# A change to a kernel

A Trainium2 kernel in raw Bass for eight cores. Each change is traced through the code before it is run; then its result is given, and at the end why.

## The inputs

From the reference program:

~~~python
kernel_name = 'mk_seq_postln_d1_jaxref_1024_95b335'
~~~

The reference program's inputs, by name, type and shape, before any split over the cores:

~~~text
L0_attn_x: float32 [2, 8192, 1024]
L0_attn_W_in: float32 [1024, 1024]
L0_attn_b_in: float32 [1024]
L0_attn_log_A: float32 [16, 64]
L0_attn_B_p: float32 [16, 64]
L0_attn_C_p: float32 [16, 64]
L0_attn_W_out: float32 [1024, 1024]
L0_attn_b_out: float32 [1024]
L0_attn_gamma: float32 [1024]
L0_attn_beta: float32 [1024]
L0_ffn_W_fc: float32 [4096, 1024]
L0_ffn_b_fc: float32 [4096]
L0_ffn_A_fc: float32 [16, 1024]
L0_ffn_B_fc: float32 [4096, 16]
L0_ffn_W_proj: float32 [1024, 4096]
L0_ffn_b_proj: float32 [1024]
L0_ffn_A_proj: float32 [16, 4096]
L0_ffn_B_proj: float32 [1024, 16]
~~~

## The kernel

This version passes the check below. Parts that the changes do not touch are left out, as marked.

~~~python
import contextlib
import numpy as np
import ml_dtypes
import concourse.bass as bass
import concourse.mybir as mybir
from concourse.bass_utils import run_bass_kernel_spmd
F32 = mybir.dt.float32
BF16 = mybir.dt.bfloat16
AF = mybir.ActivationFunctionType
ALU = mybir.AluOpType
AX = mybir.AxisListType.X
NCORES = 8
B, S, D = 2, 8192, 1024
TPC = B * S // NCORES
HALO = 512
NCH = D // 128
TT = 512
NT = TPC // TT
NB = TPC // 128
FF = 4096
NFCH = FF // 128
EPS = 1e-5
MAGIC = float(np.float32(1.5 * 2.0 ** 23))
C_BIN, C_LOGA, C_BP, C_CP = 0, 8, 16, 24
FCORD = [0, 4, 2, 6, 1, 5, 3, 7]
GPOS = {q: p for p, q in enumerate(FCORD)}
def gslot(m):
    return 4 * GPOS[m // 4] + m % 4
NDIR, NHALF = 6, 8
EORD = [8, 9, 10, 11, 12, 13, 14, 15, 6, 7]
PLACES = [6, 7, 0, 1, 3, 10, 11, 8, 9, 2, 5, 4, 6, 7, 10, 11, 8, 9, 5, 4]
AGAIN = {12 + n: (s, PLACES[:n].count(s)) for n, s in enumerate(PLACES)}
PORD = [(7, 1), (6, 4), (5, 1), (4, 4), (3, 0), (1, 1), (2, 4), (0, 0)]
def build_nc():
    nc = bass.Bass("TRN2", target_bir_lowering=False, dynamic_dma_scratch_size=2048)
    dt = lambda n, shp, dty, kind: nc.dram_tensor(n, shp, dty, kind=kind).ap()
    xTt = dt("xTt", [NT + 1, 128, 4096], F32, "ExternalInput")
    xtok = dt("xtok", [NB, 128, D], F32, "ExternalInput")
    winE = dt("winE", [128, 8, D], F32, "ExternalInput")
    woutT = dt("woutT", [128, 8, D], F32, "ExternalInput")
# ... lines 41 to 54 left out
    yout = dt("yout", [TPC, D], F32, "ExternalOutput")
    aspill = dt("aspill", [NB, 128, D], F32, "Internal")
    ospill = dt("ospill", [NB, 128, D], F32, "Internal")
    es = contextlib.ExitStack()
    with es:
        sb = lambda n, shp, dty: es.enter_context(nc.sbuf_tensor(n, shp, dty))
        sm = lambda n: es.enter_context(nc.semaphore(n))
        addr = lambda h: nc.lookup_mloc(h).addr
        gat = lambda n, shp, dty, h, off=0: nc.alloc_sbuf_tensor_at(n, shp, dty, offset=addr(h) + off)
        wfc = [sb(f"wfc{i}", [128, 2, 8, 512], BF16) for i in range(4)]
        wpj = [sb(f"wpj{i}", [128, 2, 4, D], BF16) for i in range(4)]
        ybuf = [sb(f"ybuf{i}", [128, NCH, TT], BF16) for i in range(NT)]
        G = sb("G", [128, NFCH, TT], BF16)
        lnr = [sb(f"lnr{i}", [128, D], F32) for i in range(4)]
        srb = sb("srb", [128, 2, TT], F32)
        la = sb("la", [128, 2 * D], BF16)
        lb = sb("lb", [128, 2 * D], BF16)
        idb = sb("idb", [128, 128], BF16)
        sv = sb("sv", [128, 65], F32)
        decay = sb("decay", [128, 8], F32)
        cb = sb("cb", [128, 8], F32)
        cbb = sb("cbb", [128, 8], F32)
        samax = sb("samax", [128, 34], F32)
        smx = sb("smx", [128, 2], F32)
        sscal = sb("sscal", [128, 4], F32)
        carry = sb("carry", [128, 8], F32)
        nhalf = sb("nhalf", [128, 1], F32)
        mag = sb("mag", [128, 1], F32)
        veps = sb("veps", [128, 3], F32)
        st6 = sb("st6", [128, 2, 6], F32)
        st6f = sb("st6f", [128, 2, 6], F32)
        mv1 = sb("mv1", [128, NB, 2], F32)
        sum2 = sb("sum2", [128, NB], F32)
        nmu2 = sb("nmu2", [128, NB], F32)
        ssq2 = sb("ssq2", [128, NB], F32)
        mv3 = sb("mv3", [128, NB, 2], F32)
        rs1 = sb("rs1", [128, NB], F32)
        rs2 = sb("rs2", [128, NB], F32)
        nb2 = sb("nb2", [128, NB], F32)
        rs3 = sb("rs3", [128, NB], F32)
        rawq = [gat(f"rawq{q}", [128, 4096], F32, wfc[q]) for q in range(4)]
        rawq += [gat("rawq4", [128, 4096], F32, G), gat("rawq5", [128, 4096], F32, G, 16384)]
        rawq += [gat("rawq6", [128, 4096], F32, wpj[0]), gat("rawq7", [128, 4096], F32, wpj[2])]
        rawp = [gat(f"rawp{s}", [128, 4, D], F32, wpj[s]) for s in range(4)]
        assert addr(ybuf[3]) == addr(ybuf[2]) + 8192
        rawp.append(gat("rawp4", [128, 4, D], F32, ybuf[2]))
        rre = [gat(f"rre{i}", [128, D], F32, wpj[3], 4096 * i) for i in range(4)]
        rre += [gat("rre4", [128, D], F32, ybuf[0]), gat("rre5", [128, D], F32, srb), lnr[2], lnr[3]]
        rre += [gat(f"rre{8 + i}", [128, D], F32, ybuf[2 + i // 2], 4096 * (i % 2)) for i in range(4)]
        win = gat("win", [128, 8, NCH, 128], BF16, wpj[0])
        wout = gat("wout", [128, NCH, D], BF16, wpj[1])
        xr = [gat("xr0", [128, NCH, TT], BF16, wpj[2]), gat("xr1", [128, NCH, TT], BF16, wpj[2], 8192),
              gat("xr2", [128, NCH, TT], BF16, G)]
        gbc = gat("gbc", [128, D], F32, wpj[3])
        bbc = gat("bbc", [128, D], F32, wpj[3], 4096)
        bsp = gat("bsp", [128, D], BF16, wpj[3], 8192)
        idf = gat("idf", [128, 128], F32, wpj[3], 10240)
        onb = gat("onb", [128, 128], BF16, wpj[3], 10752)
        ub = gat("ub", [128, 4, TT], BF16, la)
        gbc2 = gat("gbc2", [128, D], F32, la)
        bbc2 = gat("bbc2", [128, D], F32, lb)
        zbf = [gat("zbf0", [128, 2, D], BF16, wpj[3], 12288), gat("zbf1", [128, 2, D], BF16, srb)]
        o0 = gat("o0", [128, D], F32, ybuf[0])
        araw = gat("araw", [128, D], F32, srb)
        bpb = gat("bpb", [128, D], F32, ybuf[0], 4096)
        bt = gat("bt", [128, D], BF16, lnr[1])
        pF = es.enter_context(nc.psum_tensor("pF", [128, 2048], F32))
        pO = [es.enter_context(nc.psum_tensor(f"pO{i}", [128, D], F32)) for i in range(2)]
# ... lines 123 to 125 left out
        pH = lambda h: pF[:, 512 * h:512 * h + 512]
        pR = lambda b: pF[:, 1024:2048] if b == 2 else pO[b if b < 2 else (b - 3) % 2]
        pE = pF[:, 0:D]
        d_const = sm("d_const")
        d_bout = sm("d_bout")
        d_idb = sm("d_idb")
# ... lines 132 to 151 left out
        c_cb = sm("c_cb")
        c_nh = sm("c_nh")
        c_la = sm("c_la")
        f_full = sm("f_full")
# ... lines 156 to 160 left out
        r_free = sm("r_free")
        k_full = sm("k_full")
        k_free = sm("k_free")
        h_full = sm("h_full")
        h_free = sm("h_free")
        t_full = sm("t_full")
        t_free = sm("t_free")
        s_scan = sm("s_scan")
        s_carry = sm("s_carry")
        s_yc = sm("s_yc")
        s_amax = sm("s_amax")
        s_mx = sm("s_mx")
        s_mxt = sm("s_mxt")
        s_scal = sm("s_scal")
        s_la = sm("s_la")
        s_p1 = sm("s_p1")
        l_xb = sm("l_xb")
        l_st1 = sm("l_st1")
        l_mv1 = sm("l_mv1")
        l_ve1 = sm("l_ve1")
        l_ve2 = sm("l_ve2")
        l_pw2 = sm("l_pw2")
        l_rs1 = sm("l_rs1")
        l_t = sm("l_t")
        l_add = sm("l_add")
        l_mu2 = sm("l_mu2")
        l_sq2 = sm("l_sq2")
        l_rs2 = sm("l_rs2")
        l_zb = sm("l_zb")
        e_a = sm("e_a")
        e_st = sm("e_st")
        e_mv = sm("e_mv")
        e_ve = sm("e_ve")
        e_z = sm("e_z")
        e_rs = sm("e_rs")
        e_out = sm("e_out")
        col = lambda base, c: sv[:, base + c:base + c + 1]
        WG = 8 * (NT + 1)
        fcg = lambda t, p: WG + 32 * t + p
        XSLOT = [1, 0, 2, 1, 0]
        C_BFC, C_HM = 32, 64
        qdst = lambda q: wfc[q % 4][:, q // 4, :, :]
        OCT = {0: (0, 0), 1: (1, 0), 2: (2, 0), 3: (0, 1), 4: (1, 1), 5: (2, 1), 6: (3, 0), 7: (3, 1)}
        pdst = lambda i: wpj[OCT[i // 4][0]][:, OCT[i // 4][1], i % 4, :]
        def praw(i):
            o = i // 4
            if o < 3:
                return rawp[o][:, i % 4, :]
            return rre[AGAIN[i][0]][:]
        HALVES = [13, 16, 19, 21, 24, 26, 31, 33, 36, 38]
        XS = [0, 1, 0, 1, 4, 5, 0, 1] + [2, 3] * 4
        xs_no = lambda b: XS[b]
        xs_nth = lambda b: XS[:b].count(XS[b])
        xs_prev = lambda b: max(c for c in range(b) if XS[c] == XS[b])
        xplace = lnr + [gat(f"x{4 + i}", [128, D], F32, ybuf[2], 4096 * i) for i in range(2)]
        xsl = lambda b: xplace[XS[b]]
        AS = [0, 1, 2, 3] + [0, 1] * 6
        as_nth = lambda b: AS[:b].count(AS[b])
        aplace = lnr[:2] + [gat(f"a{2 + i}", [128, D], F32, ybuf[3], 4096 * i) for i in range(2)]
        asl = lambda b: aplace[AS[b]]
        esl = lambda j: lnr[2 + j % 2]
        osl = lambda b: esl(EORD.index(b)) if b < NHALF else o0
        zsl = lambda b: zbf[b // NHALF][:, b % 2, :]
        fold_end = {q: 4 * p + 4 for p, q in enumerate(FCORD)}
        with nc.Block() as block:
            @block.sync
            def _(q):
                q.dma_start(out=sv[:], in_=cvec).then_inc(d_const, 16)
                q.wait_ge(c_nh, 1)
                for p in (0, 32, 64):
                    q.dma_start(out=lnr[0][p:p + 1, :], in_=bout).then_inc(d_bout, 16)
                def load_q(n):
                    q.dma_start(out=rawq[n][:], in_=wfcQ[n]).then_inc(d_q[n], 16)
                def load_x(b):
                    if xs_nth(b):
                        q.wait_ge(d_sp[xs_no(b)], 16 * xs_nth(b))
                        q.wait_ge(l_zb, xs_prev(b) + 1)
                    elif b in (4, 5):
                        q.wait_ge(e_full, 8)
                    q.dma_start(out=xsl(b)[:], in_=xtok[b]).then_inc(d_xb[xs_no(b)], 16)
                def spill(b):
                    q.wait_ge(l_add, b + 1)
                    q.dma_start(out=aspill[b], in_=xsl(b)[:]).then_inc(d_sp[xs_no(b)], 16)
                def spill_o(b):
                    j = EORD.index(b)
                    q.wait_ge(e_free, 2 * j + 2)
                    q.dma_start(out=ospill[b], in_=esl(j)[:]).then_inc(d_os[j % 2], 16)
                def load_o(b):
                    j = EORD.index(b)
                    q.wait_ge(d_os[j % 2], 16 * (j // 2 + 1))
                    if b > NHALF:
                        q.wait_ge(l_add, b)
                    q.dma_start(out=o0[:], in_=ospill[b]).then_inc(d_o, 16)
                def load_p(n):
# ... lines 255 to 260 left out
                    elif s == 4:
# ... lines 262 to 264 left out
                        q.wait_ge(l_zb, 6)
                    else:
                        q.wait_ge(k_free, fold_end[6])
                    q.dma_start(out=rawp[s][:].rearrange("p c n -> p (c n)"), in_=wpjP[o]).then_inc(d_p[o], 16)
                def load_again(i):
                    place, nth = AGAIN[i]
                    if nth:
                        prev = max(c for c in AGAIN if c < i and AGAIN[c][0] == place)
                        q.wait_ge(h_free, 2 * prev + 2)
                    elif place >= 8:
                        q.wait_ge(s_amax, 30)
                    q.dma_start(out=praw(i), in_=wpjP[i // 4][:, (i % 4) * D:(i % 4 + 1) * D]
                                ).then_inc(d_re[place], 16)
                def load_a(b):
                    if b in (2, 3):
                        q.wait_ge(h_free, 2 * (25 + b))
                    elif b >= 2:
                        q.wait_ge(d_out[AS[b]], 16 * as_nth(b))
                    if b >= NHALF:
                        q.wait_ge(d_sp[xs_no(b)], 16 * (xs_nth(b) + 1))
                    q.dma_start(out=asl(b)[:], in_=aspill[b]).then_inc(d_a[AS[b]], 16)
                def store(b):
                    q.wait_ge(e_out, b + 1)
                    q.dma_start(out=yout[128 * b:128 * b + 128, :], in_=asl(b)[:]).then_inc(d_out[AS[b]], 16)
# ... lines 289 to 306 left out
                load_q(4)
                q.wait_ge(f_full, WG)
                load_q(6)
                load_q(7)
                spill_o(8)
                q.wait_ge(s_carry, WG)
                q.wait_ge(s_yc, 32)
                q.dma_start(out=araw[:], in_=afc4).then_inc(d_la, 16)
# ... lines 315 to 341 left out
                load_p(4)
                q.wait_ge(l_add, NHALF)
                load_again(12)
                load_again(13)
# ... lines 346 to 406 left out
                spill(15)
                for b in range(8, NB - 1):
                    store(b)
                    if b + 2 < NB:
                        load_a(b + 2)
                for h in range(2):
                    q.wait_ge(e_out, NB + h)
                    q.dma_start(out=yout[128 * NB - 128:128 * NB, 512 * h:512 * h + 512],
                                in_=asl(NB - 1)[:, 512 * h:512 * h + 512]).then_inc(d_out[1], 16)
                q.wait_ge(d_out[0], 16 * 7)
                q.wait_ge(d_out[1], 16 * 8)
                q.wait_ge(d_out[2], 16)
                q.wait_ge(d_out[3], 16)
            @block.gpsimd
            def _(g):
                def load_tile(n):
                    x = xr[XSLOT[n + 1]]
                    g.dma_start(out=x[:].rearrange("p c n -> p (c n)"), in_=xTt[n + 1]).then_inc(d_x[XSLOT[n + 1]], 16)
                def load_win(i):
                    e = slice(i, i + 1) if i < 2 else slice(2 * i - 2, 2 * i)
                    g.dma_start(out=win[:, e, :, :].rearrange("p e c n -> p e (c n)"),
                                in_=winE[:, e, :]).then_inc(d_win[i], 16)
                load_win(0)
                load_tile(-1)
                for i in range(1, 5):
                    load_win(i)
                g.memset(nhalf[:], -0.5)
                g.memset(lnr[0][:], 0.0).then_inc(c_nh, 1)
                load_tile(0)
                load_tile(1)
                g.wait_ge(d_bout, 48)
                g.memset(bsp[96:128, :], 0.0).then_inc(c_b, 1)
                g.wait_ge(c_b, 1)
                g.tensor_copy(bt[:], lnr[0][:]).then_inc(c_b, 1)
                g.wait_ge(c_b, 2)
                g.tensor_copy(bsp[0:32, :], lnr[0][0:32, :]).then_inc(c_b, 1)
                g.wait_ge(c_b, 3)
                g.tensor_tensor(lnr[0][:], lnr[0][:], bt[:], ALU.subtract).then_inc(c_b, 1)
                g.wait_ge(c_b, 4)
                g.tensor_copy(bsp[32:64, :], lnr[0][32:64, :]).then_inc(c_b, 1)
                g.wait_ge(c_b, 5)
                g.tensor_copy(bt[64:96, :], lnr[0][64:96, :]).then_inc(c_b, 1)
                g.wait_ge(c_b, 6)
                g.tensor_tensor(bsp[64:96, :], lnr[0][64:96, :], bt[64:96, :], ALU.subtract).then_inc(c_bsp, 1)
                g.wait_ge(c_bsp, 1)
                g.wait_ge(f_full, 8)
                load_tile(2)
                g.wait_ge(f_full, 16)
                load_tile(3)
                g.dma_start(out=wout[:], in_=woutT).then_inc(d_wout, 16)
                g.dma_start(out=lb[:], in_=bfc4).then_inc(d_lb, 16)
                def add_beta(b):
                    g.wait_ge(d_xb[xs_no(b)], 16 * (xs_nth(b) + 1))
                    g.tensor_tensor(xsl(b)[:], xsl(b)[:], (bbc if b < NHALF else bbc2)[:],
                                    ALU.add).then_inc(l_xb, 1)
                def rstd1(b):
                    g.wait_ge(l_mv1, b + 1)
                    if b:
                        g.wait_ge(l_rs1, b)
                    g.tensor_scalar(veps[:, 0:1], mv1[:, b, 1:2], EPS, None, ALU.add).then_inc(l_ve1, 1)
                    g.wait_ge(l_ve1, b + 1)
                    g.tensor_tensor(rs1[:, b:b + 1], veps[:, 0:1], nhalf[:], ALU.pow).then_inc(l_rs1, 1)
                def rstd2(b):
                    g.wait_ge(l_sq2, b + 1)
                    if b:
                        g.wait_ge(l_pw2, b)
                    g.tensor_scalar(veps[:, 1:2], ssq2[:, b:b + 1], 1.0 / D, EPS, ALU.mult,
                                    op1=ALU.add).then_inc(l_ve2, 1)
                    g.wait_ge(l_ve2, b + 1)
                    g.tensor_tensor(rs2[:, b:b + 1], veps[:, 1:2], nhalf[:], ALU.pow).then_inc(l_pw2, 1)
                    g.wait_ge(l_pw2, b + 1)
                    g.tensor_tensor(nb2[:, b:b + 1], nmu2[:, b:b + 1], rs2[:, b:b + 1], ALU.mult).then_inc(l_rs2, 1)
                def rstd3(b):
                    g.wait_ge(e_mv, b + 1)
                    if b:
                        g.wait_ge(e_rs, b)
                    g.tensor_scalar(veps[:, 2:3], mv3[:, b, 1:2], EPS, None, ALU.add).then_inc(e_ve, 1)
                    g.wait_ge(e_ve, b + 1)
                    g.tensor_tensor(rs3[:, b:b + 1], veps[:, 2:3], nhalf[:], ALU.pow).then_inc(e_rs, 1)
                def zb(b):
                    a = asl(b)
                    g.wait_ge(d_a[AS[b]], 16 * (as_nth(b) + 1))
                    g.tensor_scalar(a[:], a[:], rs2[:, b:b + 1], nb2[:, b:b + 1], ALU.mult,
                                    op1=ALU.add).then_inc(e_z, 1)
                    g.wait_ge(e_z, b + 1)
                    g.tensor_tensor(a[:], a[:], bpb[:], ALU.add).then_inc(e_a, 1)
                g.wait_ge(d_gb, 32)
                add_beta(0)
                add_beta(1)
                rstd1(0)
                g.wait_ge(s_scan, WG)
                g.memset(la[:], 0.0).then_inc(c_la, 1)
                rstd2(0)
                rstd1(1)
                add_beta(2)
                rstd2(1)
                rstd1(2)
# ... lines 504 to 557 left out
                rstd2(15)
                for b in range(8, NB):
                    rstd3(b)
                    if b + 2 < NB:
                        zb(b + 2)
            @block.tensor
            def _(t):
                def w_in(n):
                    xs = xr[XSLOT[n + 1]]
                    t.wait_ge(d_x[XSLOT[n + 1]], 16 if n < 2 else 32)
                    for e in range(NCH):
                        k0 = 8 * (n + 1) + e
                        if n < 0 and (e < 2 or e % 2 == 0):
                            t.wait_ge(d_win[e if e < 2 else e // 2 + 1], 16)
                        if k0 >= 3:
                            t.wait_ge(f_free, k0 - 2)
# ... lines 574 to 577 left out
                def w_out(b):
                    if b % 4 == 0:
                        t.wait_ge(s_yc, 8 * (b // 4) + 8)
                    if b == 0:
                        t.wait_ge(d_wout, 16)
                        t.wait_ge(c_bsp, 1)
                        t.wait_ge(d_idb, 48)
                    po = pO[b % 2] if b < NDIR else pE
                    if 2 <= b < NDIR:
                        t.wait_ge(l_add, b - 1)
                    if b == EORD[0]:
                        t.wait_ge(f_free, WG)
                    for h in range(2):
                        if b in EORD[1:]:
# ... lines 592 to 603 left out
                def trans(b):
                    t.wait_ge(l_zb, b + 1)
                    if b:
                        t.wait_ge(t_free, b)
                    for c in range(NCH):
                        mm = t.transpose(pT[:, 128 * c:128 * c + 128], zsl(b)[:, 128 * c:128 * c + 128], idb[:])
                    mm.then_inc(t_full, 1)
                def maxima(w):
                    t.wait_ge(s_mx, w + 1)
                    if w == 0:
                        t.wait_ge(f_free, WG)
                    else:
                        t.wait_ge(k_free, 32)
                    t.transpose(pM[w], smx[:, w:w + 1].broadcast_to([128, 128]), idf[:]).then_inc(s_mxt, 1)
                def fold_fc(n):
                    q, j = FCORD[n // 4], n % 4
                    if n < 2:
                        t.wait_ge(l_add, n + 5)
                    else:
                        t.wait_ge(k_free, n - 1)
                    for h in range(2):
                        c = D * (q // 4) + 128 * (2 * j + h)
                        mm = t.matmul(pO[n % 2][:, 512 * h:512 * h + 512], la[:, c:c + 128],
                                      lb[:, 512 * (q % 4):512 * (q % 4) + 512], start=True, stop=True)
                    mm.then_inc(k_full, 1)
                def fold_pj(i, h):
                    if i == 0:
                        t.wait_ge(f_free, fcg(1, 0))
                    else:
                        t.wait_ge(h_free, 2 * i + h - 1)
                    t.matmul(pH(h), la[:, 128 * (i % 16):128 * (i % 16) + 128],
                             lb[:, D * (i // 16) + 512 * h:D * (i // 16) + 512 * h + 512],
                             start=True, stop=True).then_inc(h_full, 1)
                def fc_group(tt, pos, m):
# ... lines 638 to 646 left out
                    elif pos == 0 and m < 3 and tt == 1:
                        t.wait_ge(h_free, 2 * NFCH)
                        if m == 2:
                            t.wait_ge(r_free, 3)
                    else:
                        t.wait_ge(f_free, n - 2)
                    for k in range(NCH):
# ... lines 654 to 656 left out
                def fc(tt, pos):
                    for m in range(4):
                        fc_group(tt, pos, m)
                def r_wait(b):
                    if b < 2:
                        t.wait_ge(k_free, 31 + b)
                    elif b == 2:
                        t.wait_ge(f_free, fcg(1, 0))
                        t.wait_ge(t_free, NHALF)
                    elif b < 5:
                        t.wait_ge(r_free, b - 2)
                    else:
                        t.wait_ge(r_free, b - 1)
                def proj_mm(b, h, m, first, last):
                    return t.matmul(pR(b)[:, 512 * h:512 * h + 512],
                                    G[:, gslot(m), 128 * (b % 4):128 * (b % 4) + 128],
                                    pdst(m)[:, 512 * h:512 * h + 512], start=first, stop=last)
                def proj(b):
                    r_wait(b)
                    for n in range(NFCH):
                        m = 4 * FCORD[n // 4] + n % 4
                        if b % 4 == 0:
                            t.wait_ge(f_free, fcg(b // 4, n + 1))
                        for h in range(2):
                            mm = proj_mm(b, h, m, n == 0, n == NFCH - 1)
                    mm.then_inc(r_full, 1)
                def proj_last(b):
                    r_wait(b)
                    for h in range(2):
                        for n in range(NFCH):
                            mm = proj_mm(b, h, 4 * FCORD[n // 4] + n % 4, n == 0, n == NFCH - 1)
                        mm.then_inc(r_full, 1)
# ... lines 689 to 704 left out
                w_out(15)
                fold_fc(0)
                fold_fc(1)
                w_out(6)
                fold_fc(2)
                fold_fc(3)
                trans(3)
                w_out(7)
                for n in range(4, 8):
                    fold_fc(n)
                trans(4)
                trans(5)
                for p in range(2, 8):
                    for m in range(4):
                        fold_fc(4 * p + m)
                        fc_group(0, p - 2, m)
                    if p in (3, 4):
# ... lines 722 to 760 left out
                for p in range(8):
                    fc(3, p)
                for b in range(12, NB - 1):
                    proj(b)
                proj_last(NB - 1)
            @block.scalar
            def _(s):
                s.wait_ge(d_const, 16)
                s.activation(decay[:], sv[:, C_LOGA:C_LOGA + 8], AF.Exp)
                s.drain()
                s.activation(decay[:], decay[:], AF.Ln, bias=np.float32(1.0))
                s.drain()
                s.activation(decay[:], decay[:], AF.Exp, scale=np.float32(-1.0)).then_inc(c_dec, 1)
                s.wait_ge(c_cb, 2)
                def evac_u(n):
                    e = n % 8
                    s.wait_ge(f_full, n + 1)
                    if n >= 4:
                        s.wait_ge(s_scan, n - 3)
                    s.activation(ub[:, n % 4, :], fb(n), AF.Identity, bias=cbb[:, e:e + 1],
                                 scale=cb[:, e:e + 1]).then_inc(f_free, 1)
                def y_cast(n):
                    s.wait_ge(s_scan, n + 1)
                    s.activation(ybuf[n // 8 - 1][:, n % 8, :], srb[:, n % 2, :], AF.Identity).then_inc(s_yc, 1)
                def e_evac(b):
                    j = EORD.index(b)
                    for h in range(2):
                        s.wait_ge(e_full, 2 * j + h + 1)
                        if h == 0 and j >= 2:
                            s.wait_ge(d_os[j % 2], 16 * (j // 2))
                        s.activation(esl(j)[:, 512 * h:512 * h + 512], pE[:, 512 * h:512 * h + 512],
                                     AF.Identity).then_inc(e_free, 1)
                def z_place(b):
                    if b in (NHALF, NHALF + 1):
                        s.wait_ge(h_free, 2 * 31)
                    elif b >= 2:
                        s.wait_ge(t_full, b - 1)
                def z_square(b):
                    s.wait_ge(l_mu2, b + 1)
                    z_place(b)
                    s.activation(zsl(b), xsl(b)[:], AF.Square, bias=nmu2[:, b:b + 1],
                                 accum_out=ssq2[:, b:b + 1]).then_inc(l_sq2, 1)
                def z_cast(b):
                    s.wait_ge(l_rs2, b + 1)
                    s.activation(zsl(b), xsl(b)[:], AF.Identity, scale=rs2[:, b:b + 1],
                                 bias=nb2[:, b:b + 1]).then_inc(l_zb, 1)
                def z_t(b):
                    s.wait_ge(t_full, b + 1)
                    s.activation(ybuf[b // 4][:, :, 128 * (b % 4):128 * (b % 4) + 128],
                                 pT.rearrange("p (c n) -> p c n", c=NCH), AF.Identity).then_inc(t_free, 1)
                def pass1_fc(pos, j):
                    v = rawq[FCORD[pos]][:, 1024 * j:1024 * j + 1024]
                    s.activation(v, v, AF.Identity, scale=sscal[:, 0:1], bias=mag[:]).then_inc(s_p1, 1)
                def pass1_pj(i):
                    o = i // 4
                    if o < 3:
                        s.wait_ge(d_p[o], 32 if o == 2 else 16)
                    else:
                        place, nth = AGAIN[i]
                        s.wait_ge(d_re[place], 16 * (nth + 1))
                    s.activation(praw(i), praw(i), AF.Identity, scale=sscal[:, 2:3], bias=mag[:]).then_inc(s_p1, 1)
                def gelu(tt, p):
                    n = fcg(tt, p)
                    q = FCORD[p // 4]
                    m = 4 * q + p % 4
                    s.wait_ge(f_full, n + 1)
                    if tt == 0 and p % 16 == 0:
                        s.wait_ge(k_free, fold_end[4 + p // 16])
                    if tt and p == 0:
                        s.wait_ge(r_full, 4 * tt)
                    s.activation(G[:, p, :], fb(n), AF.Gelu, bias=col(C_BFC, m),
                                 scale=sscal[:, 1:2]).then_inc(f_free, 1)
                for n in range(WG):
                    evac_u(n)
                    if n - 2 >= 8:
                        y_cast(n - 2)
                e_evac(8)
                y_cast(WG - 2)
                y_cast(WG - 1)
                e_evac(9)
                z_square(0)
# ... lines 842 to 893 left out
                    for k in range(4):
                        gelu(1, 4 * p + k)
                        if k == 1 and p in (1, 3, 5, 7):
                            z_square(8 + p // 2)
                        if k == 1 and p in (2, 4, 6):
                            z_cast(7 + p // 2)
                    if p in (2, 4, 6):
                        z_t(7 + p // 2)
                z_cast(11)
                z_t(11)
                for p in range(8):
                    for k in range(4):
                        gelu(2, 4 * p + k)
                        if k == 1 and p in (1, 3, 5, 7):
                            z_square(12 + p // 2)
                        if k == 1 and p in (2, 4, 6):
                            z_cast(11 + p // 2)
                    if p in (2, 4, 6):
                        z_t(11 + p // 2)
                z_cast(15)
                z_t(15)
                for p in range(32):
                    gelu(3, p)
            @block.vector
            def _(v):
                v.memset(mag[:], MAGIC)
                v.wait_ge(d_const, 16)
                v.tensor_tensor(cb[:], sv[:, C_CP:C_CP + 8], sv[:, C_BP:C_BP + 8], ALU.mult).then_inc(c_cb, 1)
                v.wait_ge(c_cb, 1)
                v.tensor_tensor(cbb[:], cb[:], sv[:, C_BIN:C_BIN + 8], ALU.mult).then_inc(c_cb, 1)
                v.wait_ge(c_dec, 1)
                def scan(n):
                    e = n % 8
                    v.wait_ge(f_free, n + 1)
                    if n >= 10:
                        v.wait_ge(s_yc, n - 9)
                    if n >= 2:
                        v.wait_ge(s_carry, n - 1)
                    v.tensor_tensor_scan(srb[:, n % 2, :], decay[:, e:e + 1].broadcast_to([128, TT]),
                                         ub[:, n % 4, :], carry[:, e:e + 1] if n >= 8 else 0.0,
                                         ALU.mult, ALU.add).then_inc(s_scan, 1)
                def keep(n):
                    e = n % 8
                    v.wait_ge(s_scan, n + 1)
                    if n < 8:
                        v.tensor_tensor(carry[:, e:e + 1], srb[:, n % 2, TT - 1:TT], col(C_HM, 0),
                                        ALU.mult).then_inc(s_carry, 1)
                    else:
                        v.tensor_copy(carry[:, e:e + 1], srb[:, n % 2, TT - 1:TT]).then_inc(s_carry, 1)
                def amax_q(q, h):
                    if h == 0:
                        v.wait_ge(d_q[q], 16)
                    v.tensor_reduce(samax[:, 2 * q + h:2 * q + h + 1], rawq[q][:, 2048 * h:2048 * h + 2048], AX,
                                    ALU.max, apply_absolute_value=True).then_inc(s_amax, 1)
                def amax_p(n, h):
                    o, s = PORD[n]
                    if h == 0:
                        v.wait_ge(d_p[o], 16)
                    v.tensor_reduce(samax[:, 16 + 2 * o + h:17 + 2 * o + h],
                                    rawp[s][:, 2 * h:2 * h + 2, :], mybir.AxisListType.XY,
                                    ALU.max, apply_absolute_value=True).then_inc(s_amax, 1)
                def amax_all(w):
                    v.wait_ge(s_amax, 16 * w + 16)
                    v.tensor_reduce(smx[:, w:w + 1], samax[:, 16 * w:16 * w + 16], AX, ALU.max).then_inc(s_mx, 1)
                def scales(w):
                    v.wait_ge(s_mxt, w + 1)
                    v.tensor_reduce(samax[:, 32 + w:33 + w], pM[w], AX, ALU.max)
                    v.drain()
                    v.reciprocal(sscal[:, 2 * w:2 * w + 1], samax[:, 32 + w:33 + w])
                    v.drain()
                    v.tensor_single_scalar(sscal[:, 2 * w + 1:2 * w + 2], samax[:, 32 + w:33 + w], 1.0 / 127.0,
                                           ALU.mult)
                    v.tensor_single_scalar(sscal[:, 2 * w:2 * w + 1], sscal[:, 2 * w:2 * w + 1], 127.0,
                                           ALU.mult).then_inc(s_scal, 1)
                    v.wait_ge(s_scal, w + 1)
                    v.wait_ge(d_la, 16 * (w + 1))
# ... lines 970 to 972 left out
                    if w == 0:
                        v.wait_ge(c_la, 1)
                        for g in range(2):
                            v.tensor_scalar(la[32 * g:32 * g + 32, D * g:D * g + D], araw[32 * g:32 * g + 32, :],
                                            r[32 * g:32 * g + 32, :], 2.0, ALU.mult, op1=ALU.mult
                                            ).then_inc(s_la, 1)
                    else:
                        for g in range(2):
                            v.tensor_scalar(la[0:64, D * g:D * g + D], araw[64 * g:64 * g + 64, :],
                                            r[64 * g:64 * g + 64, :], 2.0, ALU.mult, op1=ALU.mult
                                            ).then_inc(s_la, 1)
                def fold_fc(n):
                    q, j = FCORD[n // 4], n % 4
                    v.wait_ge(s_p1, n + 1)
                    v.wait_ge(k_full, n + 1)
                    if j:
                        v.wait_ge(k_free, 4 * (n // 4) + j // 2 + 1)
                    elif n:
                        v.wait_ge(k_free, n - 1)
                    v.scalar_tensor_tensor(qdst(q)[:, 2 * j:2 * j + 2, :].rearrange("p k n -> p (k n)"),
                                           rawq[q][:, 1024 * j:1024 * j + 1024], MAGIC, pO[n % 2][:],
                                           ALU.subtract, ALU.add).then_inc(k_free, 1)
                def fold_pj(i, h):
                    if h == 0:
                        v.wait_ge(s_p1, 32 + i + 1)
                    v.wait_ge(h_full, 2 * i + h + 1)
                    if 0 < 2 * i + h <= 24:
                        v.wait_ge(h_free, 2 * i + h)
                    elif i == 24:
                        v.wait_ge(h_free, 44)
                    v.scalar_tensor_tensor(pdst(i)[:, 512 * h:512 * h + 512], praw(i)[:, 512 * h:512 * h + 512], MAGIC,
                                           pH(h), ALU.subtract, ALU.add).then_inc(h_free, 1)
                def stats(src, st, mv, b, s_st, s_mv, base):
                    for h in range(2):
                        if h == 0 and base:
                            v.wait_ge(s_mv, base)
                        v.bn_stats(st[:, h, :], src[:, 512 * h:512 * h + 512]).then_inc(s_st, 1)
                    v.wait_ge(s_st, 2 * base + 2)
                    v.bn_aggr(mv[:, b, :], st[:].rearrange("p a n -> p (a n)")).then_inc(s_mv, 1)
                def ln_src(b):
                    return pO[b % 2] if b < NDIR else osl(b)
                def ln_stat1(b):
                    if b < NDIR:
                        v.wait_ge(w_full, b + 1)
                    elif b < NHALF:
                        v.wait_ge(e_free, 2 * EORD.index(b) + 2)
                    else:
                        v.wait_ge(d_o, 16 * (b - NHALF + 1))
                    stats(ln_src(b), st6, mv1, b, l_st1, l_mv1, b)
                def ln_gamma(b):
                    po = ln_src(b)
                    v.wait_ge(l_mv1, b + 1)
                    if b == 0:
                        v.wait_ge(d_gb, 32)
                    if b == NHALF:
                        v.wait_ge(d_gb2, 32)
                    v.scalar_tensor_tensor(po[:], po[:], mv1[:, b, 0:1], (gbc if b < NHALF else gbc2)[:],
                                           ALU.subtract, ALU.mult).then_inc(l_t, 1)
                def ln_add(b):
                    a = xsl(b)
                    v.wait_ge(l_t, b + 1)
                    v.wait_ge(l_rs1, b + 1)
                    v.wait_ge(l_xb, b + 1)
                    v.scalar_tensor_tensor(a[:], ln_src(b)[:], rs1[:, b:b + 1], a[:], ALU.mult,
                                           ALU.add, accum_out=sum2[:, b:b + 1]).then_inc(l_add, 1)
                def ln_stat2(b):
                    v.wait_ge(l_add, b + 1)
                    v.tensor_single_scalar(nmu2[:, b:b + 1], sum2[:, b:b + 1], -1.0 / D, ALU.mult).then_inc(l_mu2, 1)
                def ln(b):
                    ln_stat1(b)
                    ln_gamma(b)
                    ln_add(b)
                    ln_stat2(b)
                def final(b):
                    a = asl(b)
                    v.wait_ge(r_full, b + 1)
                    v.wait_ge(e_a, b + 1)
                    v.scalar_tensor_tensor(a[:], pR(b)[:], sscal[:, 3:4], a[:], ALU.mult,
                                           ALU.add).then_inc(r_free, 1)
                    v.wait_ge(r_free, b + 1)
                    stats(a, st6f, mv3, b, e_st, e_mv, b)
                    v.wait_ge(e_rs, b + 1)
                    v.tensor_scalar(a[:], a[:], mv3[:, b, 0:1], rs3[:, b:b + 1], ALU.subtract,
                                    op1=ALU.mult).then_inc(e_out, 1)
                def final_last(b):
                    a = asl(b)
                    v.wait_ge(e_a, b + 1)
                    v.wait_ge(e_mv, b)
                    for h in range(2):
                        c = slice(512 * h, 512 * h + 512)
                        v.wait_ge(r_full, b + 1 + h)
                        v.scalar_tensor_tensor(a[:, c], pR(b)[:, c], sscal[:, 3:4], a[:, c], ALU.mult,
                                               ALU.add).then_inc(r_free, 1)
                        v.wait_ge(r_free, b + 1 + h)
                        v.bn_stats(st6f[:, h, :], a[:, c]).then_inc(e_st, 1)
                    v.wait_ge(e_st, 2 * b + 2)
                    v.bn_aggr(mv3[:, b, :], st6f[:].rearrange("p a n -> p (a n)")).then_inc(e_mv, 1)
                    v.wait_ge(e_rs, b + 1)
                    for h in range(2):
                        c = slice(512 * h, 512 * h + 512)
                        v.tensor_scalar(a[:, c], a[:, c], mv3[:, b, 0:1], rs3[:, b:b + 1], ALU.subtract,
                                        op1=ALU.mult).then_inc(e_out, 1)
                for n in range(WG):
                    scan(n)
                    if n:
                        keep(n - 1)
                    if n in HALVES:
                        i = HALVES.index(n)
                        amax_q([0, 1, 2, 3, 5][i // 2], i % 2)
                keep(WG - 1)
                ln(0)
                amax_q(4, 0)
                amax_q(4, 1)
                ln(1)
                for q in (6, 7):
                    amax_q(q, 0)
                    amax_q(q, 1)
                amax_all(0)
                ln(2)
                scales(0)
                ln(3)
                ln(4)
                ln(5)
                for n in range(8):
                    fold_fc(n)
                for p in range(2, 8):
                    n, b = 4 * p, p + 4
                    norm = NDIR <= b < NHALF
                    if norm:
                        ln_stat1(b)
                    fold_fc(n)
                    if norm:
                        ln_gamma(b)
                    fold_fc(n + 1)
                    amax_p(p - 2, 0)
                    if norm:
                        ln_add(b)
                    fold_fc(n + 2)
                    amax_p(p - 2, 1)
                    if norm:
                        ln_stat2(b)
                    fold_fc(n + 3)
                for n in (6, 7):
                    amax_p(n, 0)
                    amax_p(n, 1)
                amax_all(1)
                scales(1)
                for i in range(NFCH):
                    fold_pj(i, 0)
                    fold_pj(i, 1)
                final(0)
                final(1)
                final(2)
                ln(8)
                final(3)
                ln(9)
                ln(10)
                ln(11)
                for b in range(4, 8):
                    final(b)
                for b in range(12, NB):
                    ln(b)
                for b in range(8, NB - 1):
                    final(b)
                final_last(NB - 1)
    return nc
def make_inputs_for_core(core, arrs):
# ... lines 1140 to 1143 left out
    if t0 == 0:
        xh = np.zeros((HALO, D), np.float32)
        hm = np.zeros((128, 1), np.float32)
    else:
        xh = x[b, t0 - HALO:t0, :]
        hm = np.ones((128, 1), np.float32)
    xs = x[b, t0:t0 + TPC, :]
    xall = np.concatenate([xh, xs], axis=0).reshape(NT + 1, TT, NCH, 128)
    c = np.ascontiguousarray
    def packcols(*vecs):
        return c(np.concatenate([v.reshape(NCH, 128).T for v in vecs], axis=1))
    bT = b_fcm.T
    zr = np.zeros((16, 2 * D), np.float32)
    def groups(*rows):
        return c(np.concatenate([np.pad(r, ((0, 16), (0, 0))) for r in rows], axis=0))
    return {
        "xTt": c(xall.transpose(0, 3, 2, 1).reshape(NT + 1, 128, 4096)),
        "xtok": c(xs.reshape(NB, 128, D)),
        "winE": c(w_in.reshape(8, 128, NCH, 128).transpose(3, 0, 2, 1).reshape(128, 8, D)),
        "woutT": c(w_out.T.reshape(8, 128, D).transpose(1, 0, 2)),
# ... lines 1164 to 1197 left out
~~~

## The check

Each version is built for the chip and then run in the instruction-level simulator with its race detector on. The run must end, and the outputs must be finite and agree with the reference within bounds. A version can fail by a data race, a semaphore race, a deadlock, NaN or inf, wrong values, a read of memory that it has not written, or a refusal by the build. The simulator fills memory that was never written with NaN and refuses most reads of bytes that still belong to an earlier tile. The race detector takes semaphore waits and drains, with what follows from them, as order. Queue order serves between TensorE's matmuls and transposes, except in the row-tile case below; on another engine it does not order a compute instruction's write after an earlier compute instruction's read, whatever the distance. It also counts as data races, when nothing orders them, two engines on one PSUM bank and 32-partition quadrant, reads included; two matmuls from different row tiles of one tiling mode into one bank and quadrant; and two Pool instructions in which different Q7 cores both read or both write the same 16 partitions, the cores being counted from each operand's start partition. A wait on an engine's compute instruction covers its earlier compute instructions. Most reads of SBUF or PSUM bytes last written under another tensor's name are refused, padding included.

## Change 1, to the kernel above

~~~diff
--- before.py
+++ after.py
@@ -85,7 +85,6 @@
         st6f = sb("st6f", [128, 2, 6], F32)
         mv1 = sb("mv1", [128, NB, 2], F32)
         sum2 = sb("sum2", [128, NB], F32)
-        nmu2 = sb("nmu2", [128, NB], F32)
         ssq2 = sb("ssq2", [128, NB], F32)
         mv3 = sb("mv3", [128, NB, 2], F32)
         rs1 = sb("rs1", [128, NB], F32)
@@ -183,7 +182,6 @@
         l_rs1 = sm("l_rs1")
         l_t = sm("l_t")
         l_add = sm("l_add")
-        l_mu2 = sm("l_mu2")
         l_sq2 = sm("l_sq2")
         l_rs2 = sm("l_rs2")
         l_zb = sm("l_zb")
@@ -226,7 +224,7 @@
             @block.sync
             def _(q):
                 q.dma_start(out=sv[:], in_=cvec).then_inc(d_const, 16)
-                q.wait_ge(c_nh, 1)
+                q.wait_ge(c_nh, 2)
                 for p in (0, 32, 64):
                     q.dma_start(out=lnr[0][p:p + 1, :], in_=bout).then_inc(d_bout, 16)
                 def load_q(n):
@@ -430,10 +428,9 @@
                 load_tile(-1)
                 for i in range(1, 5):
                     load_win(i)
-                g.memset(nhalf[:], -0.5)
-                g.memset(lnr[0][:], 0.0).then_inc(c_nh, 1)
                 load_tile(0)
                 load_tile(1)
+                g.wait_ge(c_nh, 2)
                 g.wait_ge(d_bout, 48)
                 g.memset(bsp[96:128, :], 0.0).then_inc(c_b, 1)
                 g.wait_ge(c_b, 1)
@@ -449,12 +446,29 @@
                 g.wait_ge(c_b, 6)
                 g.tensor_tensor(bsp[64:96, :], lnr[0][64:96, :], bt[64:96, :], ALU.subtract).then_inc(c_bsp, 1)
                 g.wait_ge(c_bsp, 1)
+                def keep(n):
+                    e = n % 8
+                    g.wait_ge(s_scan, n + 1)
+                    if n:
+                        g.wait_ge(s_carry, n)
+                    if n < 8:
+                        g.tensor_tensor(carry[:, e:e + 1], srb[:, n % 2, TT - 1:TT], col(C_HM, 0),
+                                        ALU.mult).then_inc(s_carry, 1)
+                    else:
+                        g.tensor_copy(carry[:, e:e + 1], srb[:, n % 2, TT - 1:TT]).then_inc(s_carry, 1)
+                g.wait_ge(d_const, 16)
+                for n in range(8):
+                    keep(n)
                 g.wait_ge(f_full, 8)
                 load_tile(2)
+                for n in range(8, 16):
+                    keep(n)
                 g.wait_ge(f_full, 16)
                 load_tile(3)
                 g.dma_start(out=wout[:], in_=woutT).then_inc(d_wout, 16)
                 g.dma_start(out=lb[:], in_=bfc4).then_inc(d_lb, 16)
+                for n in range(16, WG):
+                    keep(n)
                 def add_beta(b):
                     g.wait_ge(d_xb[xs_no(b)], 16 * (xs_nth(b) + 1))
                     g.tensor_tensor(xsl(b)[:], xsl(b)[:], (bbc if b < NHALF else bbc2)[:],
@@ -470,12 +484,13 @@
                     g.wait_ge(l_sq2, b + 1)
                     if b:
                         g.wait_ge(l_pw2, b)
-                    g.tensor_scalar(veps[:, 1:2], ssq2[:, b:b + 1], 1.0 / D, EPS, ALU.mult,
+                    g.tensor_scalar(veps[:, 1:2], ssq2[:, b:b + 1], 1.0 / D ** 3, EPS, ALU.mult,
                                     op1=ALU.add).then_inc(l_ve2, 1)
                     g.wait_ge(l_ve2, b + 1)
                     g.tensor_tensor(rs2[:, b:b + 1], veps[:, 1:2], nhalf[:], ALU.pow).then_inc(l_pw2, 1)
                     g.wait_ge(l_pw2, b + 1)
-                    g.tensor_tensor(nb2[:, b:b + 1], nmu2[:, b:b + 1], rs2[:, b:b + 1], ALU.mult).then_inc(l_rs2, 1)
+                    g.tensor_scalar(nb2[:, b:b + 1], sum2[:, b:b + 1], rs2[:, b:b + 1], -1.0 / D, ALU.mult,
+                                    op1=ALU.mult).then_inc(l_rs2, 1)
                 def rstd3(b):
                     g.wait_ge(e_mv, b + 1)
                     if b:
@@ -796,9 +811,9 @@
                     elif b >= 2:
                         s.wait_ge(t_full, b - 1)
                 def z_square(b):
-                    s.wait_ge(l_mu2, b + 1)
+                    s.wait_ge(l_add, b + 1)
                     z_place(b)
-                    s.activation(zsl(b), xsl(b)[:], AF.Square, bias=nmu2[:, b:b + 1],
+                    s.activation(zsl(b), xsl(b)[:], AF.Square, scale=-float(D), bias=sum2[:, b:b + 1],
                                  accum_out=ssq2[:, b:b + 1]).then_inc(l_sq2, 1)
                 def z_cast(b):
                     s.wait_ge(l_rs2, b + 1)
@@ -916,6 +931,8 @@
                     gelu(3, p)
             @block.vector
             def _(v):
+                v.memset(nhalf[:], -0.5).then_inc(c_nh, 1)
+                v.memset(lnr[0][:], 0.0).then_inc(c_nh, 1)
                 v.memset(mag[:], MAGIC)
                 v.wait_ge(d_const, 16)
                 v.tensor_tensor(cb[:], sv[:, C_CP:C_CP + 8], sv[:, C_BP:C_BP + 8], ALU.mult).then_inc(c_cb, 1)
@@ -932,14 +949,6 @@
                     v.tensor_tensor_scan(srb[:, n % 2, :], decay[:, e:e + 1].broadcast_to([128, TT]),
                                          ub[:, n % 4, :], carry[:, e:e + 1] if n >= 8 else 0.0,
                                          ALU.mult, ALU.add).then_inc(s_scan, 1)
-                def keep(n):
-                    e = n % 8
-                    v.wait_ge(s_scan, n + 1)
-                    if n < 8:
-                        v.tensor_tensor(carry[:, e:e + 1], srb[:, n % 2, TT - 1:TT], col(C_HM, 0),
-                                        ALU.mult).then_inc(s_carry, 1)
-                    else:
-                        v.tensor_copy(carry[:, e:e + 1], srb[:, n % 2, TT - 1:TT]).then_inc(s_carry, 1)
                 def amax_q(q, h):
                     if h == 0:
                         v.wait_ge(d_q[q], 16)
@@ -1035,14 +1044,10 @@
                     v.wait_ge(l_xb, b + 1)
                     v.scalar_tensor_tensor(a[:], ln_src(b)[:], rs1[:, b:b + 1], a[:], ALU.mult,
                                            ALU.add, accum_out=sum2[:, b:b + 1]).then_inc(l_add, 1)
-                def ln_stat2(b):
-                    v.wait_ge(l_add, b + 1)
-                    v.tensor_single_scalar(nmu2[:, b:b + 1], sum2[:, b:b + 1], -1.0 / D, ALU.mult).then_inc(l_mu2, 1)
                 def ln(b):
                     ln_stat1(b)
                     ln_gamma(b)
                     ln_add(b)
-                    ln_stat2(b)
                 def final(b):
                     a = asl(b)
                     v.wait_ge(r_full, b + 1)
@@ -1074,12 +1079,9 @@
                                         op1=ALU.mult).then_inc(e_out, 1)
                 for n in range(WG):
                     scan(n)
-                    if n:
-                        keep(n - 1)
                     if n in HALVES:
                         i = HALVES.index(n)
                         amax_q([0, 1, 2, 3, 5][i // 2], i % 2)
-                keep(WG - 1)
                 ln(0)
                 amax_q(4, 0)
                 amax_q(4, 1)
@@ -1110,8 +1112,7 @@
                     fold_fc(n + 2)
                     amax_p(p - 2, 1)
                     if norm:
-                        ln_stat2(b)
-                    fold_fc(n + 3)
+                        fold_fc(n + 3)
                 for n in (6, 7):
                     amax_p(n, 0)
                     amax_p(n, 1)
~~~

### Trace

1. Hunks in order.
 - `nmu2` and semaphore `l_mu2` are removed.
 - Sync's `c_nh` wait goes from 1 to 2.
 - Pool loses its memsets of `nhalf` and `lnr[0]` and gains `g.wait_ge(c_nh, 2)`.
 - Pool gains `keep(n)` for n = 0..39 in three groups, touching `carry`, `srb`, `s_scan`, `s_carry`.
 - `rstd2` uses 1/D³, and `nb2` comes from `sum2`, `rs2` and -1/D.
 - `z_square` waits on `l_add`, with scale -D and bias `sum2`.
 - Vector gains the two memsets with `c_nh` increments.
 - Vector loses `keep`, `ln_stat2` and their calls.
 - In the loop over p in 2..7, `ln_stat2(b)` goes and `fold_fc(n + 3)` is now indented under `if norm:`.

2. Start-up. Can `c_nh` reach 2? Vector's first two instructions each add 1 and wait on nothing. Sync then writes rows 0, 32 and 64 of `lnr[0]`, after the zeroing, since the second increment is that memset's. Pool waits for `c_nh` 2 and `d_bout` 48 before reading `lnr[0]`. `nhalf` is read by Pool's `pow` ops, after the same wait. Closed by `g.wait_ge(c_nh, 2)`.

3. `keep` on Pool against `scan` on Vector. `keep(0)` waits `s_scan` 1, reads `srb[:,0,511]` and `sv` (after `d_const` 16), and raises `s_carry` to 1. `scan(2)` rewrites `srb` half 0 and waits `s_carry` 1, so the read is finished. `scan(8)` reads `carry[:,0]` and waits `s_carry` 7, past `keep(0)`. `keep(8)` rewrites that column only after `s_scan` 9, when `scan(8)` has finished. Last trip: `keep(39)` waits `s_scan` 40 and `s_carry` 39, and makes `s_carry` 40 = WG, which the `araw` load awaits. The operands are SBUF only, as Pool requires. Each `keep` waits for its predecessor, and the first follows `c_bsp`, so the Q7-core hazard that the Trainium skill's GPSIMD page describes is covered by semaphores.

4. Could Pool's position stall the scans? After `keep(0..7)` it loads tile 2; tiles -1, 0 and 1 were queued earlier, so the PE has groups up to 23 available. `keep(8..15)` need only tile 0's groups, then tile 3, `wout` and `lb` are queued, and `keep(16..39)` use tiles 1 to 3. The matmul groups for tile 2 need `load_tile(2)`, already issued by then. The printed part of `w_in` bounds the PE by `f_free`, fed by evacuations that wait on `s_scan`. No cycle appears here; four lines of `w_in` are left out.

5. Statistics. Square of (-D·x + sum) is D²(x - mean)². Summed over D and divided by D³, it gives the variance, so `1.0 / D ** 3` is right. `nb2 = sum2 * rs2 * (-1/D)` equals -mean·rs2, the former product. ScalarE reads `sum2` after `l_add` b + 1, whose increment is on the instruction that writes it. Pool reads `sum2` after `l_sq2` b + 1, which follows that ScalarE instruction and so `l_add`. The discarded square in `zsl` is large but finite in bf16. The bias pointer and the scalar pointer with an immediate are forms used elsewhere here.

6. The removed `ln_stat2` held a Vector wait on `l_add` b + 1. What followed it? `ln(1)` writes `st6` after `wait_ge(s_mv, base)` on `l_mv1`, and `pO` is refilled by `w_out` only after `l_add`, or by `fold_fc` after `l_add` n + 5. `load_o` waits on `l_add` before overwriting `o0`. The waits that protect these buffers are still printed.

7. The loop over p. `norm = NDIR <= b < NHALF` with b = p + 4 is 6 <= b < 8, hence true for p = 2 and 3 only. The new text ends with
 `if norm:` / `fold_fc(n + 3)`.
 For p = 2 Vector folds 8, 9, 10, 11; for p = 3 it folds 12..15. For p = 4 (n = 16, b = 8) it folds 16, 17, 18 and skips 19. Likewise 23, 27 and 31 never run.

8. Does the missing fold strand a wait? Vector's `fold_fc` is the printed source of `k_free`, one per call. After n = 0..18 the count is 19. At p = 5 comes `fold_fc(20)`: j = 0, so it waits `k_free` n - 1 = 19, which holds. On the PE, `fold_fc(20)` also waits for 19, and `fold_fc(21)` for 20. Vector's `fold_fc(20)` raises `k_free` to 20.
 Next is Vector's `fold_fc(21)`: q = FCORD[5], j = 1, and the line is `v.wait_ge(k_free, 4 * (n // 4) + j // 2 + 1)` = 20 + 0 + 1 = 21. The count is 20. The next increment would come from this very instruction, and every later one lies behind it in Vector's queue. No other printed engine increments `k_free`. The wait cannot be met.

9. Does a data hazard come earlier because of the shifted count? PE `fold_fc(21)` overwrites `pO[1]` when `k_free` is 20, which now means fold 20. The last Vector read of `pO[1]` was fold 17, at count 18, so it is ordered. `pO[0]` for n = 20 waits 19, after fold 18's read. `load_p`'s printed `fold_end[6]` = 16 is reached with folds 0..15 all run. The count 20 could mislead another waiter only in lines left out of `load_p` or `fc_group`; nothing printed does so.

10. What else stops: gelu at p = 16 waits `fold_end[5]` = 24, `maxima(1)` waits `k_free` 32, and `r_wait` asks for 31 and 32. None can arrive with Vector halted, and even all of its remaining calls would give only 28.

11. Weighing. The moved `keep`, the memsets and the rescaled variance close on printed waits. The re-indented `fold_fc(n + 3)` leaves Vector waiting for `k_free` 21 at 20 on every schedule, since the missing count belongs to an instruction that no longer exists. No earlier race was found. The forecast is a deadlock.

Verdict before the run: it deadlocks (chance of passing: 2 in 100).

### Result

The version deadlocked.

~~~text
DeadlockException: Deadlock detected!
simulate(): machine quiescent with 5 timeline(s) still parked — deadlock:
  Core 0: DVE waits for an instruction of its own.
  Core 0: DVE is stuck at I-5436 (EventSemaphore, just before kernel.py:1001): k_free (Sem182) is 20 and must be >= 21. DVE I-5437 (TensorScalarPtr, kernel.py:1001) would add 1, but comes 1 instruction after this wait, on the same engine; 7 more instructions would add to it.
  Core 0: PL is stuck at I-640 (EventSemaphore, just before kernel.py:535): k_full (Sem181) is 22 and must be >= 32. PE I-1872 (Matmult, kernel.py:641) would add 1, but comes 2 instructions after I-1870, where PE is stuck; 9 more instructions would add to it.
  Core 0: SP is stuck at I-190 (EventSemaphore, just before kernel.py:266): s_amax (Sem190) is 22 and must be >= 24. DVE I-5439 (TensorReduce, kernel.py:961) would add 1, but comes 3 instructions after I-5436, where DVE is stuck; 9 more instructions would add to it.
  Core 0: ACT is stuck at I-4695 (EventSemaphore, just before kernel.py:846): f_full (Sem174) is 54 and must be >= 55. PE I-1881 (Matmult, kernel.py:669) would add 1, but comes 11 instructions after I-1870, where PE is stuck; 113 more instructions would add to it.
  Core 0: PE is stuck at I-1870 (EventSemaphore, just before kernel.py:641): k_free (Sem182) is 20 and must be >= 21. DVE I-5437 (TensorScalarPtr, kernel.py:1001) would add 1, but comes 1 instruction after I-5436, where DVE is stuck; 7 more instructions would add to it.
~~~

## Trying a fix

Steps 7 and 8 found it: DVE holds k_free at 20 and needs 21 for `fold_fc(21)`, because `fold_fc(19)` was skipped under `if norm:`. PE, at `fold_fc(22)`, needs the same 21. The repair must run `fold_fc(n + 3)` for every p.

~~~diff
--- before.py
+++ after.py
@@ -1112,6 +1112,5 @@
                     fold_fc(n + 2)
                     amax_p(p - 2, 1)
-                    if norm:
-                        fold_fc(n + 3)
+                    fold_fc(n + 3)
                 for n in (6, 7):
                     amax_p(n, 0)
~~~

With the call outside the condition, Vector runs folds 0 to 31, `k_free` reaches 32 and each count again names its own fold. All of `wfc` is folded. The remaining risk is a fault hidden behind the halt: a race from the removed `ln_stat2` waits, or an error bound missed by the rescaled variance. The printed waits and the arithmetic of steps 5 and 6 speak against both. Chance of passing: 94 in 100.

The patched version passed the check.

The pass confirms that the build, the deadlock check, the race detector and the value comparison accept the patched version; it was not run on a chip. The patch cures the fault, adds no wait beyond those inside the restored `fold_fc` calls and takes back only the indentation of `fold_fc(n + 3)`. The moved `keep`, the Vector memsets and the rescaled variance were tested only together, so none of them is proven alone. The printed code shows no second place to mend.

## Why change 1 failed

The rule comes from the code and the message: a wait cannot be met by an increment queued behind it on its own engine. Before the change, `fold_fc(n + 3)` stood at loop level and the `if norm:` above it covered only `ln_stat2(b)`, so each value of p gave four increments of `k_free`. A chip would hang too (not run): the Trainium skill's page on debugging hangs names unsatisfiable semaphore waits as a cause.

The trace in hindsight. Step 8 decided it, on the skipped calls that step 7 found. Step 10's total of 28 also agrees with the message: the count reached, plus I-5437, plus the 7 more instructions listed. Steps 4 and 9 leaned partly on left-out lines of `w_in`, `load_p` and `fc_group`, and said so. The patched version keeps the moved `keep`, so its pass closes the doubt of step 4 for this check. The doubt of step 9 concerned the shifted count, which the patch removes, so the pass does not test it.

To carry over. When a removed call was the body of an `if`, check which statement the condition now covers; if that statement increments a semaphore, recount the semaphore for an iteration where the condition is false.
